# First version of a single-core gated GNN layer: pre-layernorm, precomputed node projection tables, a windowed edge pipeline with a general fallback, and the node update

A Trainium2 kernel in raw Bass, reviewed for correctness before it was run.

## The reference

~~~python
import numpy as np
import jax
import jax.numpy as jnp
def _softmax(x, axis=-1):
    return jax.nn.softmax(x, axis=axis)
def _gelu(x):
    return jax.nn.gelu(x, approximate=True)
def _silu(x):
    return jax.nn.silu(x)
def _sigmoid(x):
    return jax.nn.sigmoid(x)
def _layernorm(x, axis=-1, eps=1e-05):
    m = jnp.mean(x, axis=axis, keepdims=True)
    v = jnp.var(x, axis=axis, keepdims=True)
    return (x - m) / jnp.sqrt(v + eps)
def _scatter_add(tgt, idx, src, axis=0):
    return tgt.at[idx].add(src)
def _segment_sum(src, seg, n):
    return jax.ops.segment_sum(src, seg, n)
kernel_name = 'mk_gnn_preln_d1_gnn_r8_b1e2e4'
def setup_inputs(seed: int=0):
    np.random.seed(seed)
    _w = jnp.asarray
    def _rec_inputs():
        import jax
        import jax.numpy as jnp
        _gk = jax.random.key(seed)
        x = -0.000202 + 1 * jax.random.normal(jax.random.fold_in(_gk, 1), (6250, 128), jnp.float32)
        src = jax.random.randint(jax.random.fold_in(_gk, 2), (200000,), 0, 6250, jnp.int32)
        dst = jax.random.randint(jax.random.fold_in(_gk, 3), (200000,), 0, 6250, jnp.int32)
        _o = jnp.argsort(dst, stable=True)
        src = src[_o]
        dst = dst[_o]
        edge_attr_64 = 0.000196303 + 1.00016 * jax.random.normal(jax.random.fold_in(_gk, 11), (200000, 64), jnp.float32)
        return (x, src, dst, edge_attr_64)
    x, src, dst, edge_attr_64 = _rec_inputs()
    def _L0_gnn_setup():
        import jax, jax.numpy as jnp
        import numpy as np
        N, E = (6250, 50000)
        NODE_DIM, EDGE_DIM = (128, 64)
        MSG_IN = 2 * NODE_DIM + EDGE_DIM
        key = jax.random.key(seed)
        ks = jax.random.split(key, 12)
        h = jax.random.normal(ks[0], (N, NODE_DIM), dtype=jnp.float32)
        edge_index = jax.random.randint(ks[1], (2, E), 0, N, dtype=jnp.int64)
        e = jax.random.normal(ks[2], (E, EDGE_DIM), dtype=jnp.float32)
        def lin(k, fan_in, fan_out):
            bound = 1.0 / np.sqrt(fan_in)
            k1, k2 = jax.random.split(k)
            w = jax.random.uniform(k1, (fan_in, fan_out), minval=-bound, maxval=bound, dtype=jnp.float32)
            b = jax.random.uniform(k2, (fan_out,), minval=-bound, maxval=bound, dtype=jnp.float32)
            return (w, b)
        w1, b1 = lin(ks[3], MSG_IN, NODE_DIM)
        w2, b2 = lin(ks[4], NODE_DIM, NODE_DIM)
        wg, bg = lin(ks[5], MSG_IN, NODE_DIM)
        wu, bu = lin(ks[6], 2 * NODE_DIM, NODE_DIM)
        return {'h': h, 'edge_index': edge_index, 'e': e, 'w1': w1, 'b1': b1, 'w2': w2, 'b2': b2, 'wg': wg, 'bg': bg, 'wu': wu, 'bu': bu}
    _L0_gnn_all = _L0_gnn_setup()
    _L0_gnn_in = {k: v for k, v in _L0_gnn_all.items() if k in ('w1', 'b1', 'w2', 'b2', 'wg', 'bg', 'wu', 'bu')}
    del _L0_gnn_all
    return {'x': x, 'src': src, 'dst': dst, 'edge_attr_64': edge_attr_64, 'L0_gnn_w1': _L0_gnn_in['w1'], 'L0_gnn_b1': _L0_gnn_in['b1'], 'L0_gnn_w2': _L0_gnn_in['w2'], 'L0_gnn_b2': _L0_gnn_in['b2'], 'L0_gnn_wg': _L0_gnn_in['wg'], 'L0_gnn_bg': _L0_gnn_in['bg'], 'L0_gnn_wu': _L0_gnn_in['wu'], 'L0_gnn_bu': _L0_gnn_in['bu']}
def reference(x, src, dst, edge_attr_64, L0_gnn_w1, L0_gnn_b1, L0_gnn_w2, L0_gnn_b2, L0_gnn_wg, L0_gnn_bg, L0_gnn_wu, L0_gnn_bu):
    import jax
    import jax.numpy as jnp
    def _L0_gnn_ref(h, edge_index, e, w1, b1, w2, b2, wg, bg, wu, bu):
        import jax, jax.numpy as jnp
        import numpy as np
        N, E = (6250, 50000)
        NODE_DIM, EDGE_DIM = (128, 64)
        MSG_IN = 2 * NODE_DIM + EDGE_DIM
        src, dst = (edge_index[0], edge_index[1])
        msg_in = jnp.concatenate([h[src], h[dst], e], axis=-1)
        messages = jax.nn.silu(msg_in @ w1 + b1) @ w2 + b2
        gates = jax.nn.sigmoid(msg_in @ wg + bg)
        messages = messages * gates
        n = h.shape[0]
        agg = jax.ops.segment_sum(messages, dst, num_segments=n)
        deg = jax.ops.segment_sum(jnp.ones((dst.shape[0],), h.dtype), dst, num_segments=n)
        agg = agg / jnp.maximum(deg, 1.0)[:, None]
        h_new = jax.nn.silu(jnp.concatenate([h, agg], axis=-1) @ wu + bu)
        return h_new
    edge_index = jnp.stack([src, dst])
    h = jnp.maximum(_layernorm(x, axis=-1), 0.0)
    x = x + _L0_gnn_ref(h, edge_index, edge_attr_64, L0_gnn_w1, L0_gnn_b1, L0_gnn_w2, L0_gnn_b2, L0_gnn_wg, L0_gnn_bg, L0_gnn_wu, L0_gnn_bu)
    return x
_drawn_inputs = setup_inputs
def setup_inputs(seed=0):
    import zlib
    import numpy as np
    out = dict(_drawn_inputs(seed))
    spreads = {}
    factors = {'edge_attr_64': 8.0,
     'L0_gnn_w1': 5.781,
     'L0_gnn_b1': 8.0,
     'L0_gnn_w2': 6.419,
     'L0_gnn_b2': 8.0,
     'L0_gnn_wg': 8.0,
     'L0_gnn_bg': 26.633,
     'L0_gnn_bu': 3.366}
    for name, (base, spread) in spreads.items():
        noise = np.random.default_rng([zlib.crc32(name.encode()), seed]).standard_normal(out[name].shape)
        drawn = base * np.exp(spread * noise) if base else spread * noise
        out[name] = jnp.asarray(drawn.astype(out[name].dtype))
    for name, factor in factors.items():
        out[name] = (out[name] * factor).astype(out[name].dtype)
    return out
~~~

## The kernel

A first version; none has passed the check yet.

The kernel normalises the nodes, projects them once through the source and destination parts of `w1` and `wg`, and stores the results as two DRAM tables. It then streams the sorted edges in 196 chunks of 1024. Source rows are gathered. Destination rows come from a 64-node window through a one-hot block stacked under the edge features, so one matmul yields both parts. Messages and degrees are summed per window in PSUM and added into `sums`, and a flag selects a slower general path if any chunk leaves its window. A last block forms the means, applies the update weights and adds the residual.

~~~python
import concourse.bass as bass
from concourse import mybir
from contextlib import ExitStack
N, E, D, ED = 6250, 200000, 128, 64
P = 128
TILES = 8
HALF = TILES // 2
CHUNK = TILES * P
CHUNKS = -(-E // CHUNK)
REPEATED = CHUNKS * CHUNK - E
ROUNDS = CHUNKS // 2
WINDOW = 64
LAST_BASE = N - WINDOW
NTILES = -(-N // P)
NODE_REPEATED = NTILES * P - N
WIDE = 512
WIDES = -(-N // WIDE)
NPAD = WIDES * WIDE
FOREIGN = -1.0e6
EPS = 1e-5
GROUP = 7
NGROUPS = NTILES // GROUP
assert CHUNKS % 2 == 0 and NTILES % GROUP == 0
def node_start(t):
    return min(t * P, N - P)
def gnn_program(nc, x, src_ch, dst_rows, dst_cols, dst_first, e_ch, w1, b1, w2, b2, wg, bg, wu, bu, out):
    fp32, bf16, i32 = mybir.dt.float32, mybir.dt.bfloat16, mybir.dt.int32
    ALU = mybir.AluOpType
    ACT = mybir.ActivationFunctionType
    AX = mybir.AxisListType.X
    ds = bass.ds
    src_table = nc.dram_tensor("src_table", [N, 2 * D], fp32, kind="Internal").ap()
    dst_table = nc.dram_tensor("dst_table", [N, 2 * D], fp32, kind="Internal").ap()
    src_rows2 = src_ch.rearrange("c p t -> (c p) t")
    e_rows = e_ch.rearrange("c f n -> (c f) n")
    ctx = ExitStack()
    with ctx:
        def sb(name, shape, dt=fp32):
            return ctx.enter_context(nc.sbuf_tensor(name, shape, dt))
        def pb(name, shape):
            return ctx.enter_context(nc.psum_tensor(name, shape, fp32))
        def sem(name):
            return ctx.enter_context(nc.semaphore(name))
        xs = sb("xs", [P, NTILES, D])
        hT = sb("hT", [P, NTILES, P])
        sums = sb("sums", [P, 2, NPAD])
        h = sums[:, 0, 0:NTILES * D].rearrange("p (t d) -> p t d", d=D)
        squares = sums[:, 1, 0:NTILES * D].rearrange("p (t d) -> p t d", d=D)
        stat = sb("stat", [P, 3, NTILES])
        w_node = sb("w_node", [P, 4 * D])
        bias_dst = sb("bias_dst", [P, 2 * D])
        bias_up = sb("bias_up", [P, D])
        w2_sb = sb("w2_sb", [P, D])
        wu_sb = sb("wu_sb", [P, 2, D])
        b2_all = sb("b2_all", [P, 2, D])
        b2_parts = sb("b2_parts", [P, HALF, D], bf16)
        ident = sb("ident", [P, P])
        ones_bf = sb("ones_bf", [P, P], bf16)
        ones = sb("ones", [P, P])
        iota_i = sb("iota_i", [P, WIDE], i32)
        iota_f = sb("iota_f", [P, WIDE])
        row_i = sb("row_i", [P, 1], i32)
        row_f = sb("row_f", [P, 1])
        dcol_i = sb("dcol_i", [P, CHUNKS * TILES], i32)
        dcol = sb("dcol", [P, CHUNKS * TILES])
        drel = sb("drel", [P, CHUNKS * TILES])
        first_i = sb("first_i", [P, CHUNKS], i32)
        base_i = sb("base_i", [P, CHUNKS], i32)
        base_f = sb("base_f", [P, CHUNKS])
        own_node = sb("own_node", [P, CHUNKS])
        outside = sb("outside", [P, 2])
        flag_i = sb("flag_i", [1, 1], i32)
        lhs = [sb(f"lhs{k}", [P, CHUNK]) for k in range(2)]
        rhs = [sb(f"rhs{k}", [P, 2 * D]) for k in range(2)]
        dst_row = [sb(f"dst_row{k}", [P, CHUNK], i32) for k in range(2)]
        idx = [sb(f"idx{k}", [P, TILES], i32) for k in range(2)]
        gath = [sb(f"gath{k}", [P, TILES, 2 * D]) for k in range(2)]
        z = [sb(f"z{k}", [P, HALF, 2 * D]) for k in range(2)]
        sig = [sb(f"sig{k}", [P, HALF, 2 * D]) for k in range(2)]
        act_in = [sb(f"a{k}", [P, HALF, D]) for k in range(2)]
        act_T = [sb(f"aT{k}", [P, HALF * P]) for k in range(2)]
        msg = [sb(f"msg{k}", [P, HALF, D]) for k in range(2)]
        hot = [sb(f"hot{k}", [P, TILES, WINDOW]) for k in range(2)]
        hot_bf = [sb(f"hot_bf{k}", [P, TILES, WINDOW], bf16) for k in range(2)]
        stage = [gath[k // 4].rearrange("p t c -> p (t c)")[:, (k % 4) * 512:(k % 4 + 1) * 512] for k in range(8)]
        zp = [pb(f"zp{k}", [P, HALF * 2 * D]) for k in range(2)]
        tp = pb("tp", [P, 512])
        mp = [pb(f"mp{k}", [P, 512]) for k in range(2)]
        sp_ = pb("sum_p", [P, 512])
        x_in = sem("x_in")
        w_in = sem("w_in")
        d_in = sem("d_in")
        ready = sem("ready")
        iota_made = sem("iota_made")
        v = sem("v")
        centred = sem("centred")
        squared = sem("squared")
        var_done = sem("var_done")
        dev_done = sem("dev_done")
        h_done = sem("h_done")
        t_done = sem("t_done")
        ht_done = sem("ht_done")
        tab_done = sem("tab_done")
        staged_src = sem("staged_src")
        staged_dst = sem("staged_dst")
        stored = [sem(f"stored{k}") for k in range(8)]
        outside_done = sem("outside_done")
        outside_sum = sem("outside_sum")
        flag_done = sem("flag_done")
        N_W = 14
        with nc.Block() as block:
            @block.sync
            def _(sp):
                for g in range(NGROUPS):
                    t0, t1 = g * GROUP, (g + 1) * GROUP
                    whole = min(t1, N // P)
                    sp.dma_start(xs[:, t0:whole, :], x[t0 * P:whole * P, :].rearrange("(t p) d -> p t d", p=P)) \
                        .then_inc(x_in, 16)
                sp.dma_start(xs[:, NTILES - 1, :], x[N - P:N, :]).then_inc(x_in, 16)
                for t in range(NTILES):
                    skip = NODE_REPEATED if t == NTILES - 1 else 0
                    n0 = node_start(t)
                    sp.wait_ge(staged_src, t + 1)
                    sp.dma_start(src_table[n0 + skip:n0 + P, :], stage[t % 8][skip:P, 0:2 * D]).then_inc(stored[t % 8], 16)
                    sp.wait_ge(staged_dst, t + 1)
                    sp.dma_start(dst_table[n0 + skip:n0 + P, :], stage[t % 8][skip:P, 2 * D:4 * D]) \
                        .then_inc(stored[t % 8], 16)
                for k in range(8):
                    sp.wait_ge(stored[k], 32 * len(range(k, NTILES, 8)))
            @block.gpsimd
            def _(pool):
                pool.memset(ident[:, :], 0.0).then_inc(iota_made, 1)
                pool.wait_ge(iota_made, 1)
                pool.affine_select(out=ident[:, :], in_=ident[:, :], compare_op=ALU.not_equal, fill=1.0,
                                   base=0, pattern=[[-1, P]], channel_multiplier=1).then_inc(ready, 1)
                pool.memset(ones_bf[:, :], 1.0).then_inc(ready, 1)
                pool.memset(ones[:, :], 1.0).then_inc(ready, 1)
                pool.iota(iota_i[:, :], pattern=[[1, WIDE]], base=0, channel_multiplier=0).then_inc(ready, 1)
                pool.iota(row_i[:, :], pattern=[[0, 1]], base=-WINDOW, channel_multiplier=1).then_inc(ready, 1)
                pool.memset(b2_parts[:, :, :], 0.0).then_inc(ready, 1)
            @block.scalar
            def _(act):
                for k, w in enumerate((w1, wg)):
                    act.dma_start(w_node[:, k * D:(k + 1) * D], w[0:D, :]).then_inc(w_in, 16)
                    act.dma_start(w_node[:, (2 + k) * D:(3 + k) * D], w[D:2 * D, :]).then_inc(w_in, 16)
                    for r in rhs:
                        act.dma_start(r[0:ED, k * D:(k + 1) * D], w[2 * D:2 * D + ED, :]).then_inc(w_in, 16)
                act.dma_start(bias_dst[:, 0:D], b1[None, :].to_broadcast([P, D])).then_inc(w_in, 16)
                act.dma_start(bias_dst[:, D:2 * D], bg[None, :].to_broadcast([P, D])).then_inc(w_in, 16)
                act.dma_start(bias_up[:, :], bu[None, :].to_broadcast([P, D])).then_inc(w_in, 16)
                act.dma_start(b2_all[:, 0, :], b2[None, :].to_broadcast([P, D])).then_inc(w_in, 16)
                act.dma_start(w2_sb[:, :], w2[:, :]).then_inc(w_in, 16)
                act.dma_start(wu_sb[:, :, :], wu.rearrange("(k p) d -> p k d", p=P)).then_inc(w_in, 16)
                act.dma_start(dcol_i[:, :], dst_cols[:, :]).then_inc(d_in, 16)
                act.dma_start(first_i[:, :], dst_first[:, :].to_broadcast([P, CHUNKS])).then_inc(d_in, 16)
                for g in range(NGROUPS):
                    act.wait_ge(centred, g + 1)
                    s = slice(g * GROUP, (g + 1) * GROUP)
                    nc.scalar.activation(squares[:, s, :], h[:, s, :], ACT.Square).then_inc(squared, 1)
                for g in range(NGROUPS):
                    act.wait_ge(var_done, g + 1)
                    s = slice(g * GROUP, (g + 1) * GROUP)
                    nc.scalar.activation(stat[:, 2, s], stat[:, 1, s], ACT.Sqrt).then_inc(dev_done, 1)
                for t in range(NTILES):
                    act.wait_ge(t_done, t + 1)
                    nc.scalar.copy(hT[:, t, :], tp[:, 0:P]).then_inc(ht_done, 1)
                    act.wait_ge(tab_done, t + 1)
                    if t >= 8:
                        act.wait_ge(stored[t % 8], 32 * (t // 8))
                    nc.scalar.copy(stage[t % 8][:, 0:2 * D], zp[t % 2][:, 0:2 * D]).then_inc(staged_src, 1)
            @block.vector
            def _(dve):
                links = [0]
                def link(ins):
                    links[0] += 1
                    ins.then_inc(v, 1)
                    dve.wait_ge(v, links[0])
                for g in range(NGROUPS):
                    dve.wait_ge(x_in, 16 * (NGROUPS + 1))
                    s = slice(g * GROUP, (g + 1) * GROUP)
                    link(nc.vector.tensor_reduce(stat[:, 0, s], xs[:, s, :], AX, ALU.add))
                    link(nc.vector.tensor_scalar(stat[:, 0, s], stat[:, 0, s], 1.0 / D, None, ALU.mult))
                    nc.vector.tensor_tensor(h[:, s, :], xs[:, s, :],
                                            stat[:, 0, s].unsqueeze(2).to_broadcast([P, GROUP, D]),
                                            ALU.subtract).then_inc(centred, 1)
                for g in range(NGROUPS):
                    dve.wait_ge(squared, g + 1)
                    s = slice(g * GROUP, (g + 1) * GROUP)
                    link(nc.vector.tensor_reduce(stat[:, 1, s], squares[:, s, :], AX, ALU.add))
                    nc.vector.tensor_scalar(stat[:, 1, s], stat[:, 1, s], 1.0 / D, EPS, ALU.mult, ALU.add) \
                        .then_inc(var_done, 1)
                    dve.wait_ge(dev_done, g + 1)
                    link(nc.vector.reciprocal(stat[:, 2, s], stat[:, 2, s]))
                    nc.vector.scalar_tensor_tensor(out=h[:, s, :], in0=h[:, s, :], scalar=0.0,
                                                   in1=stat[:, 2, s].unsqueeze(2).to_broadcast([P, GROUP, D]),
                                                   op0=ALU.max, op1=ALU.mult).then_inc(h_done, 1)
                dve.wait_ge(w_in, 16 * N_W)
                dve.wait_ge(ready, 6)
                dve.wait_ge(d_in, 32)
                link(nc.vector.tensor_scalar(base_f[:, :], first_i[:, :], float(LAST_BASE), None, ALU.min))
                nc.vector.tensor_copy(base_i[:, :], base_f[:, :])
                nc.vector.tensor_copy(iota_f[:, :], iota_i[:, :])
                link(nc.vector.tensor_copy(row_f[:, :], row_i[:, :]))
                nc.vector.tensor_scalar(own_node[:, :], base_f[:, :], row_f[:, 0:1], None, ALU.add)
                link(nc.vector.tensor_copy(dcol[:, :], dcol_i[:, :]))
                link(nc.vector.tensor_tensor(drel[:, :].rearrange("p (c t) -> p c t", t=TILES),
                                             dcol[:, :].rearrange("p (c t) -> p c t", t=TILES),
                                             base_f[:, :].unsqueeze(2).to_broadcast([P, CHUNKS, TILES]), ALU.subtract))
                lo = nc.vector.tensor_reduce(outside[:, 0:1], drel[:, :], AX, ALU.min)
                link(lo)
                link(nc.vector.tensor_reduce(outside[:, 1:2], drel[:, :], AX, ALU.max))
                link(nc.vector.tensor_scalar(outside[:, 0:1], outside[:, 0:1], 0.0, None, ALU.is_lt))
                nc.vector.tensor_scalar(outside[:, 1:2], outside[:, 1:2], float(WINDOW - 1), None, ALU.is_gt) \
                    .then_inc(outside_done, 1)
                c0 = (CHUNKS - 1) * TILES
                full, rest = REPEATED // P, REPEATED % P
                dve.wait_ge(v, links[0])
                for m in (drel, dcol):
                    link(nc.vector.memset(m[:, c0:c0 + full], FOREIGN))
                    if rest:
                        link(nc.vector.memset(m[0:rest, c0 + full:c0 + full + 1], FOREIGN))
                link(nc.vector.tensor_copy(b2_parts[0:1, 0, :], b2_all[0:1, 0, :]))
                for row in (WINDOW // 2, WINDOW):
                    r = slice(row, row + 1)
                    link(nc.vector.tensor_copy(b2_parts[r, 0, :], b2_all[r, 0, :]))
                    link(nc.vector.tensor_tensor(b2_all[r, 1, :], b2_all[r, 0, :], b2_parts[r, 0, :], ALU.subtract))
                    link(nc.vector.tensor_copy(b2_parts[r, 0, :], b2_all[r, 1, :]))
                r = slice(WINDOW, WINDOW + 1)
                link(nc.vector.tensor_tensor(b2_all[r, 0, :], b2_all[r, 1, :], b2_parts[r, 0, :], ALU.subtract))
                link(nc.vector.tensor_copy(b2_parts[r, 0, :], b2_all[r, 0, :]))
                for j in range(1, HALF):
                    link(nc.vector.tensor_copy(b2_parts[0:96, j, :], b2_parts[0:96, 0, :]))
                for t in range(NTILES):
                    dve.wait_ge(staged_src, t + 1)
                    nc.vector.tensor_tensor(stage[t % 8][:, 2 * D:4 * D], zp[t % 2][:, 2 * D:4 * D], bias_dst[:, :],
                                            ALU.add).then_inc(staged_dst, 1)
                dve.wait_ge(outside_sum, 1)
                nc.vector.tensor_copy(flag_i[:, :], mp[0][0:1, 0:1]).then_inc(flag_done, 1)
                dve.wait_ge(t_done, NTILES)
                nc.vector.memset(sums[:, :, :], 0.0)
            @block.tensor
            def _(pe):
                pe.wait_ge(ready, 6)
                pe.wait_ge(w_in, 16 * N_W)
                for t in range(NTILES):
                    if t % GROUP == 0:
                        pe.wait_ge(h_done, t // GROUP + 1)
                    if t >= 1:
                        pe.wait_ge(ht_done, t)
                    nc.tensor.transpose(tp[:, 0:P], h[:, t, :], ident[:, :]).then_inc(t_done, 1)
                    pe.wait_ge(ht_done, t + 1)
                    if t >= 2:
                        pe.wait_ge(staged_dst, t - 1)
                    nc.tensor.matmul(zp[t % 2][:, 0:512], hT[:, t, :], w_node[:, :], start=True, stop=True) \
                        .then_inc(tab_done, 1)
                pe.wait_ge(outside_done, 1)
                nc.tensor.matmul(mp[0][0:1, 0:1], outside[:, 0:1], ones[:, 0:1], start=True, stop=False)
                nc.tensor.matmul(mp[0][0:1, 0:1], outside[:, 1:2], ones[:, 0:1], start=False, stop=True) \
                    .then_inc(outside_sum, 1)
        lhs_in = [sem(f"lhs_in{k}") for k in range(2)]
        dst_in = [sem(f"dst_in{k}") for k in range(2)]
        idx_in = [sem(f"idx_in{k}") for k in range(2)]
        gathered = [sem(f"gathered{j}") for j in range(4)]
        opened = sem("opened")
        hotT_done = sem("hotT_done")
        hot_done = sem("hot_done")
        hot_bf_done = sem("hot_bf_done")
        z_done = sem("z_done")
        z_sum = sem("z_sum")
        sig_done = sem("sig_done")
        a_done = sem("a_done")
        tr_done = sem("tr_done")
        aT_done = sem("aT_done")
        w2_done = sem("w2_done")
        msg_done = sem("msg_done")
        added = sem("added")
        sums_done = sem("sums_done")
        g_start = sem("g_start")
        g_in = sem("g_in")
        g_rows = sem("g_rows")
        g_z = sem("g_z")
        g_zs = sem("g_zs")
        g_sig = sem("g_sig")
        g_a = sem("g_a")
        g_t = sem("g_t")
        g_aT = sem("g_aT")
        g_w2 = sem("g_w2")
        g_msg = sem("g_msg")
        g_hot = sem("g_hot")
        g_sum = sem("g_sum")
        g_v = sem("g_v")
        g_windows = sem("g_windows")
        gdst = dst_row[0][:, 0:TILES]
        iota_w = iota_f[:, :]
        hot_w = hot[1].rearrange("p t n -> p (t n)")[:, 0:WIDE]
        rel_w = [outside[:, 0:1], outside[:, 1:2]]
        def branches(eng, general, windowed):
            general_case = eng.value_load(flag_i[0:1, 0:1], min_val=0, max_val=2 * P)
            with eng.If(general_case > 0):
                general()
            with eng.Else():
                windowed()
            eng.nop()
        with nc.Block() as block:
            @block.sync
            def _(sp):
                def windowed():
                    def load(i, k, first):
                        c = 2 * i + k
                        if not first:
                            for j in (2 * k, 2 * k + 1):
                                sp.wait_ge(gathered[j], 64 * i)
                        sp.dma_start(idx[k][:, :], src_rows2[ds(c * P, P), :]).then_inc(idx_in[k], 16)
                        if not first:
                            sp.wait_ge(z_done, 2 * c - 2)
                        base = sp.value_load(base_i[0:1, ds(c, 1)], min_val=0, max_val=LAST_BASE)
                        sp.dma_start(dst_row[k][WINDOW:P, :], dst_rows[ds(c, 1), :].to_broadcast([WINDOW, CHUNK])) \
                            .then_inc(dst_in[k], 16)
                        sp.dma_start(rhs[k][WINDOW:P, :], dst_table[ds(base, WINDOW), :]).then_inc(lhs_in[k], 16)
                        sp.dma_start(lhs[k][0:ED, :], e_rows[ds(c * ED, ED), :]).then_inc(lhs_in[k], 16)
                    for k in range(2):
                        load(0, k, True)
                    with sp.Fori(1, ROUNDS) as i:
                        for k in range(2):
                            load(i, k, False)
                def general():
                    with sp.Fori(0, CHUNKS) as c:
                        sp.wait_ge(g_start, TILES * c + 1)
                        sp.dma_start(idx[0][:, :], src_rows2[ds(c * P, P), :]).then_inc(g_in, 16)
                        sp.dma_start(gdst, dst_cols[:, ds(c * TILES, TILES)]).then_inc(g_in, 16)
                        sp.dma_start(lhs[0][0:ED, :], e_rows[ds(c * ED, ED), :]).then_inc(g_in, 16)
                branches(sp, general, windowed)
            @block.gpsimd
            def _(pool):
                def gather(table, to, index):
                    return pool.indirect_dma_start(out=to, out_offset=None, in_=table[:, :],
                                                   in_offset=bass.IndirectOffsetOnAxis(ap=index, axis=0))
                def windowed():
                    def gathers(i, first):
                        for j in range(4):
                            k, h0 = j // 2, (j % 2) * HALF
                            if h0 == 0:
                                pool.wait_ge(idx_in[k], 16 * (i + 1))
                            if not first:
                                pool.wait_ge(z_sum, 4 * i + j - 3)
                            pool.sem_inc(opened, 1)
                            for t in range(h0, h0 + HALF):
                                pool.indirect_dma_start(
                                    out=gath[k][:, t, :], out_offset=None, in_=src_table[:, :],
                                    in_offset=bass.IndirectOffsetOnAxis(ap=idx[k][:, t:t + 1], axis=0)).then_inc(gathered[j], 16)
                    gathers(0, True)
                    with pool.Fori(1, ROUNDS) as i:
                        gathers(i, False)
                def general():
                    pool.sem_inc(g_start, 1)
                    with pool.Fori(0, CHUNKS) as c:
                        pool.wait_ge(g_in, 48 * (c + 1))
                        for t in range(TILES):
                            pool.wait_ge(g_start, TILES * c + t + 1)
                            pool.sem_inc(opened, 1)
                            gather(src_table, gath[0][:, 0, :], idx[0][:, t:t + 1]).then_inc(g_rows, 16)
                            gather(dst_table, gath[0][:, 1, :], gdst[:, t:t + 1]).then_inc(g_rows, 16)
                branches(pool, general, windowed)
            @block.scalar
            def _(act):
                def windowed():
                    def half(s, c, j, first):
                        b = j % 2
                        act.wait_ge(z_sum, s + 1)
                        if not first:
                            act.wait_ge(msg_done, s - 1)
                        nc.scalar.activation(sig[b][:, :, :], z[b][:, :, :], ACT.Sigmoid).then_inc(sig_done, 1)
                        if b == 0:
                            k = j // 2
                            act.wait_ge(hot_done, c + 1)
                            if not first:
                                act.wait_ge(added, 2 * c - 2)
                            nc.scalar.copy(hot_bf[k][:, :, :], hot[k][:, :, :]).then_inc(hot_bf_done, 1)
                        act.wait_ge(tr_done, s + 1)
                        if not first:
                            act.wait_ge(w2_done, s - 1)
                        nc.scalar.copy(act_T[b][:, :], tp[:, :]).then_inc(aT_done, 1)
                    for j in range(4):
                        half(j, j // 2, j, j < 2)
                    with act.Fori(1, ROUNDS) as i:
                        for j in range(4):
                            half(4 * i + j, 2 * i + j // 2, j, False)
                def general():
                    with act.Fori(0, CHUNKS) as c:
                        for t in range(TILES):
                            n = TILES * c + t + 1
                            act.wait_ge(g_zs, n)
                            nc.scalar.activation(sig[0][:, 0, :], z[0][:, 0, :], ACT.Sigmoid).then_inc(g_sig, 1)
                            act.wait_ge(g_t, n)
                            nc.scalar.copy(act_T[0][:, 0:P], tp[:, 0:P]).then_inc(g_aT, 1)
                branches(act, general, windowed)
            @block.vector
            def _(dve):
                def windowed():
                    def hot_rows(c, k, round_end, first):
                        dve.wait_ge(dst_in[k], 16 * round_end)
                        if not first:
                            dve.wait_ge(z_done, 2 * c - 2)
                        nc.vector.tensor_scalar(lhs[k][WINDOW:P, :], dst_row[k][WINDOW:P, :],
                                                own_node[WINDOW:P, ds(c, 1)], None, ALU.is_equal) \
                            .then_inc(hotT_done, 1)
                    def hot_cols(c, k, first):
                        if not first:
                            dve.wait_ge(added, 2 * c - 2)
                            dve.wait_ge(hot_bf_done, c - 1)
                        nc.vector.tensor_tensor(
                            hot[k][:, :, :], iota_f[:, 0:WINDOW].unsqueeze(1).to_broadcast([P, TILES, WINDOW]),
                            drel[:, ds(c * TILES, TILES)].unsqueeze(2).to_broadcast([P, TILES, WINDOW]),
                            ALU.is_equal).then_inc(hot_done, 1)
                    def z_add(s, j, round_end, first):
                        b = j % 2
                        dve.wait_ge(z_done, s + 1)
                        dve.wait_ge(gathered[j], 64 * round_end)
                        if not first:
                            dve.wait_ge(sig_done, s - 1)
                            dve.wait_ge(a_done, s - 1)
                        nc.vector.tensor_tensor(
                            z[b][:, :, :], zp[b][:, :].rearrange("p (t c) -> p t c", t=HALF),
                            gath[j // 2][:, b * HALF:(b + 1) * HALF, :], ALU.add).then_inc(z_sum, 1)
                    def a_mul(s, j, first):
                        b = j % 2
                        dve.wait_ge(sig_done, s + 1)
                        if not first:
                            dve.wait_ge(tr_done, s - 1)
                        nc.vector.tensor_tensor(act_in[b][:, :, :], z[b][:, :, 0:D], sig[b][:, :, 0:D],
                                                ALU.mult).then_inc(a_done, 1)
                    def gate(s, j, first):
                        b = j % 2
                        dve.wait_ge(w2_done, s + 1)
                        dve.wait_ge(sig_done, s + 1)
                        if not first:
                            dve.wait_ge(added, s - 1)
                        nc.vector.tensor_tensor(msg[b][:, :, :], mp[b][:, :].rearrange("p (t c) -> p t c", t=HALF),
                                                sig[b][:, :, D:2 * D], ALU.mult).then_inc(msg_done, 1)
                    def add_window(c):
                        dve.wait_ge(added, 2 * c + 2)
                        base = dve.value_load(base_i[0:1, ds(c, 1)], min_val=0, max_val=LAST_BASE)
                        to = sums[:, :, ds(base, WINDOW)]
                        if not (isinstance(c, int) and c == 0):
                            dve.wait_ge(sums_done, c)
                        nc.vector.tensor_tensor(to, to, sp_[:, 0:2 * WINDOW].rearrange("p (k n) -> p k n", k=2),
                                                ALU.add).then_inc(sums_done, 1)
                    def steps(i, first=False, last=False):
                        for j in range(4):
                            s, c = 4 * i + j, 2 * i + j // 2
                            ahead = j == 1 or (j == 3 and not last)
                            z_add(s, j, i + 1, first and j < 2)
                            if ahead:
                                hot_rows(c + 1, (j // 2 + 1) % 2, i + 1 + j // 2, first and j == 1)
                            if not (first and j == 0):
                                gate(s - 1, (j - 1) % 4, first and j <= 2)
                            a_mul(s, j, first and j < 2)
                            if j % 2 and not (first and j == 1):
                                add_window(c - 1)
                            if ahead:
                                hot_cols(c + 1, (j // 2 + 1) % 2, first and j == 1)
                    hot_rows(0, 0, 1, True)
                    hot_cols(0, 0, True)
                    steps(0, first=True)
                    with dve.Fori(1, ROUNDS - 1) as i:
                        steps(i)
                    steps(ROUNDS - 1, last=True)
                    gate(4 * ROUNDS - 1, 3, False)
                    add_window(CHUNKS - 1)
                def general():
                    with dve.Fori(0, CHUNKS) as c:
                        for t in range(TILES):
                            n = TILES * c + t + 1
                            dve.wait_ge(g_z, n)
                            dve.wait_ge(g_rows, 32 * n)
                            nc.vector.tensor_tensor(z[0][:, 1, :], zp[0][:, 0:2 * D], gath[0][:, 0, :], ALU.add) \
                                .then_inc(g_v, 1)
                            dve.wait_ge(g_v, (WIDES + 2) * (n - 1) + 1)
                            nc.vector.tensor_tensor(z[0][:, 0, :], z[0][:, 1, :], gath[0][:, 1, :], ALU.add) \
                                .then_inc(g_zs, 1)
                            dve.wait_ge(g_sig, n)
                            nc.vector.tensor_tensor(act_in[0][:, 0, :], z[0][:, 0, 0:D], sig[0][:, 0, 0:D], ALU.mult) \
                                .then_inc(g_a, 1)
                            dve.wait_ge(g_w2, n)
                            nc.vector.tensor_tensor(msg[0][:, 0, :], mp[0][:, 0:D], sig[0][:, 0, D:2 * D], ALU.mult) \
                                .then_inc(g_msg, 1)
                            nc.vector.tensor_copy(rel_w[0], dcol[:, ds(c * TILES + t, 1)]).then_inc(g_v, 1)
                            with dve.Fori(0, WIDES) as w:
                                done = (WIDES + 2) * (n - 1) + 2 + w
                                dve.wait_ge(g_v, done)
                                nc.vector.tensor_scalar(hot_w, iota_w, rel_w[0], None, ALU.is_equal).then_inc(g_hot, 1)
                                dve.wait_ge(g_hot, WIDES * (n - 1) + w + 1)
                                nc.vector.tensor_scalar(rel_w[0], rel_w[0], -float(WIDE), None, ALU.add).then_inc(g_v, 1)
                                dve.wait_ge(g_sum, WIDES * (n - 1) + w + 1)
                                to = sums[:, 0, ds(w * WIDE, WIDE)]
                                nc.vector.tensor_tensor(to, to, zp[1][:, 0:WIDE], ALU.add)
                                to = sums[:, 1, ds(w * WIDE, WIDE)]
                                nc.vector.tensor_tensor(to, to, zp[1][:, WIDE:2 * WIDE], ALU.add)
                            nc.vector.tensor_copy(rel_w[1], rel_w[0]).then_inc(g_start, 1)
                branches(dve, general, windowed)
            @block.tensor
            def _(pe):
                def bias(to, width):
                    nc.tensor.matmul(to, ones_bf[:, :], b2_parts.rearrange("p t d -> p (t d)")[:, 0:width],
                                     start=True, stop=True, skip_group_check=True)
                def windowed():
                    def transposes(s, j, first):
                        pe.wait_ge(a_done, s + 1)
                        if not first:
                            pe.wait_ge(aT_done, s)
                        for t in range(HALF):
                            last = nc.tensor.transpose(tp[:, t * P:(t + 1) * P], act_in[j % 2][:, t, :], ident[:, :])
                        last.then_inc(tr_done, 1)
                    def z_products(s, c, j, round_end, first):
                        k, b = j // 2, j % 2
                        if b == 0:
                            pe.wait_ge(lhs_in[k], 32 * round_end)
                            pe.wait_ge(hotT_done, c + 1)
                        if not first:
                            pe.wait_ge(z_sum, s - 1)
                        for t in range(HALF):
                            e0 = (b * HALF + t) * P
                            last = nc.tensor.matmul(zp[b][:, t * 2 * D:(t + 1) * 2 * D], lhs[k][:, e0:e0 + P],
                                                    rhs[k][:, :], start=(t % 2 == 0), stop=True, skip_group_check=True)
                        last.then_inc(z_done, 1)
                    def w2_products(s, j, first):
                        b = j % 2
                        pe.wait_ge(aT_done, s + 1)
                        if not first:
                            pe.wait_ge(msg_done, s - 1)
                        bias(mp[b][:, :], HALF * D)
                        for t in range(HALF):
                            last = nc.tensor.matmul(mp[b][:, t * D:(t + 1) * D], act_T[b][:, t * P:(t + 1) * P],
                                                    w2_sb[:, :], start=False, stop=True, skip_group_check=True)
                        last.then_inc(w2_done, 1)
                    def add_messages(s, c, j, first):
                        k, b = j // 2, j % 2
                        pe.wait_ge(msg_done, s + 1)
                        if b == 0:
                            pe.wait_ge(hot_done, c + 1)
                            pe.wait_ge(hot_bf_done, c + 1)
                            if not first:
                                pe.wait_ge(sums_done, c)
                        for t in range(HALF):
                            nc.tensor.matmul(sp_[:, 0:WINDOW], msg[b][:, t, :], hot[k][:, b * HALF + t, :],
                                             start=(b == 0 and t == 0), stop=True, skip_group_check=True)
                        for t in range(HALF):
                            last = nc.tensor.matmul(sp_[:, WINDOW:2 * WINDOW], ones_bf[:, :],
                                                    hot_bf[k][:, b * HALF + t, :],
                                                    start=False, stop=True, skip_group_check=True)
                        last.then_inc(added, 1)
                    def steps(i, first):
                        for j in range(4):
                            s, c = 4 * i + j, 2 * i + j // 2
                            if not (first and j == 0):
                                transposes(s - 1, (j - 1) % 4, first and j == 1)
                            z_products(s, c, j, i + 1, first and j < 2)
                            if not (first and j == 0):
                                w2_products(s - 1, (j - 1) % 4, first and j <= 2)
                            if not (first and j < 2):
                                add_messages(s - 2, c - 1, (j - 2) % 4, first and j < 4)
                    steps(0, True)
                    with pe.Fori(1, ROUNDS) as i:
                        steps(i, False)
                    s = 4 * ROUNDS
                    transposes(s - 1, 3, False)
                    w2_products(s - 1, 3, False)
                    add_messages(s - 2, CHUNKS - 1, 2, False)
                    add_messages(s - 1, CHUNKS - 1, 3, False)
                def general():
                    with pe.Fori(0, CHUNKS) as c:
                        pe.wait_ge(g_in, 48 * (c + 1))
                        for t in range(TILES):
                            n = TILES * c + t + 1
                            pe.wait_ge(g_start, n)
                            nc.tensor.matmul(zp[0][:, 0:2 * D], lhs[0][0:ED, t * P:(t + 1) * P], rhs[0][0:ED, :],
                                             start=True, stop=True).then_inc(g_z, 1)
                            pe.wait_ge(g_a, n)
                            nc.tensor.transpose(tp[:, 0:P], act_in[0][:, 0, :], ident[:, :]).then_inc(g_t, 1)
                            pe.wait_ge(g_aT, n)
                            bias(mp[0][:, 0:D], D)
                            nc.tensor.matmul(mp[0][:, 0:D], act_T[0][:, 0:P], w2_sb[:, :], start=False, stop=True,
                                             skip_group_check=True) \
                                .then_inc(g_w2, 1)
                            pe.wait_ge(g_msg, n)
                            pe.sem_inc(g_windows, 1)
                            with pe.Fori(0, WIDES) as w:
                                pe.wait_ge(g_hot, WIDES * (n - 1) + w + 1)
                                nc.tensor.matmul(zp[1][:, 0:WIDE], msg[0][:, 0, :], hot_w, start=True, stop=True)
                                nc.tensor.matmul(zp[1][:, WIDE:2 * WIDE], ones[:, :], hot_w, start=True, stop=True) \
                                    .then_inc(g_sum, 1)
                branches(pe, general, windowed)
        degree_done = sem("degree_done")
        share_done = sem("share_done")
        mean_done = sem("mean_done")
        silu_done = sem("silu_done")
        up_done = sem("up_done")
        biased = sem("biased")
        gated = sem("gated")
        final_done = sem("final_done")
        out_stored = [sem(f"out_stored{k}") for k in range(4)]
        QUADS = -(-NTILES // 4)
        u_in = [z[k].rearrange("p t c -> p (t c)")[:, 0:512] for k in range(2)]
        u_sig = [sig[k].rearrange("p t c -> p (t c)")[:, 0:512] for k in range(2)]
        u_out = [gath[k // 4].rearrange("p t c -> p (t c)")[:, (k % 4) * 512:(k % 4 + 1) * 512] for k in range(4)]
        up = [mp[0], mp[1]]
        with nc.Block() as block:
            @block.vector
            def _(dve):
                part = NPAD // 4
                for q in range(4):
                    s = slice(q * part, (q + 1) * part)
                    nc.vector.tensor_scalar(sums[:, 1, s], sums[:, 1, s], 1.0, None, ALU.max).then_inc(degree_done, 1)
                    dve.wait_ge(degree_done, q + 1)
                    nc.vector.reciprocal(sums[:, 1, s], sums[:, 1, s]).then_inc(share_done, 1)
                    dve.wait_ge(share_done, q + 1)
                    nc.vector.tensor_tensor(sums[:, 0, s], sums[:, 0, s], sums[:, 1, s], ALU.mult) \
                        .then_inc(mean_done, 1)
                for q in range(QUADS):
                    b, tiles = q % 2, min(4, NTILES - 4 * q)
                    w = tiles * D
                    dve.wait_ge(up_done, q + 1)
                    if q >= 2:
                        dve.wait_ge(final_done, q - 1)
                        dve.wait_ge(gated, q - 1)
                    nc.vector.tensor_tensor(u_in[b][:, 0:w].rearrange("p (t d) -> p t d", d=D),
                                            up[b][:, 0:w].rearrange("p (t d) -> p t d", d=D),
                                            bias_up[:, :].unsqueeze(1).to_broadcast([P, tiles, D]),
                                            ALU.add).then_inc(biased, 1)
                    dve.wait_ge(gated, q + 1)
                    if q >= 4:
                        dve.wait_ge(out_stored[q % 4], 16 * (q // 4))
                    nc.vector.tensor_tensor(u_sig[b][:, 0:w], u_in[b][:, 0:w], u_sig[b][:, 0:w], ALU.mult) \
                        .then_inc(silu_done, 1)
                    dve.wait_ge(silu_done, q + 1)
                    nc.vector.tensor_tensor(u_out[q % 4][:, 0:w], u_sig[b][:, 0:w],
                                            xs[:, 4 * q:4 * q + tiles, :].rearrange("p t d -> p (t d)"),
                                            ALU.add).then_inc(final_done, 1)
            @block.scalar
            def _(act):
                for q in range(QUADS):
                    b, w = q % 2, min(4, NTILES - 4 * q) * D
                    act.wait_ge(biased, q + 1)
                    if q >= 2:
                        act.wait_ge(final_done, q - 1)
                    nc.scalar.activation(u_sig[b][:, 0:w], u_in[b][:, 0:w], ACT.Sigmoid).then_inc(gated, 1)
            @block.tensor
            def _(pe):
                for q in range(QUADS):
                    b, tiles = q % 2, min(4, NTILES - 4 * q)
                    if q >= 2:
                        pe.wait_ge(biased, q - 1)
                    for t in range(4 * q, 4 * q + tiles):
                        n0 = node_start(t)
                        pe.wait_ge(mean_done, min(4, (n0 + P - 1) // (NPAD // 4) + 1))
                        o = up[b][:, (t % 4) * D:(t % 4 + 1) * D]
                        nc.tensor.matmul(o, hT[:, t, :], wu_sb[:, 0, :], start=True, stop=True, skip_group_check=True)
                        last = nc.tensor.matmul(o, sums[:, 0, n0:n0 + P], wu_sb[:, 1, :], start=False, stop=True,
                                                skip_group_check=True)
                    last.then_inc(up_done, 1)
            @block.sync
            def _(sp):
                for q in range(QUADS):
                    tiles = min(4, NTILES - 4 * q)
                    sp.wait_ge(final_done, q + 1)
                    if tiles == 4:
                        sp.dma_start(out[4 * q * P:4 * (q + 1) * P, :].rearrange("(t p) d -> p t d", p=P),
                                     u_out[q % 4][:, :].rearrange("p (t d) -> p t d", d=D)).then_inc(out_stored[q % 4], 16)
                    else:
                        sp.dma_start(out[N - P + NODE_REPEATED:N, :], u_out[q % 4][NODE_REPEATED:P, 0:D]) \
                            .then_inc(out_stored[q % 4], 16)
                for k in range(4):
                    sp.wait_ge(out_stored[k], 16 * len(range(k, QUADS, 4)))
def kernel(**inputs):
    import numpy as np
    import concourse.bacc as bacc
    from concourse.bass_utils import run_bass_kernel_spmd as run
    edge = np.concatenate([np.arange((CHUNKS - 1) * CHUNK), np.arange(E - CHUNK, E)])
    src = np.asarray(inputs["src"])[edge].reshape(CHUNKS, TILES, P)
    dst = np.asarray(inputs["dst"])[edge].reshape(CHUNKS, TILES, P)
    e = np.asarray(inputs["edge_attr_64"])[edge].reshape(CHUNKS, CHUNK, ED)
    arrays = {
        "x": inputs["x"],
        "src_ch": src.transpose(0, 2, 1),
        "dst_rows": dst.reshape(CHUNKS, CHUNK),
        "dst_cols": dst.transpose(2, 0, 1).reshape(P, CHUNKS * TILES),
        "dst_first": dst[:, 0, 0].reshape(1, CHUNKS),
        "e_ch": e.transpose(0, 2, 1),
        **{k: inputs["L0_gnn_" + k] for k in ("w1", "b1", "w2", "b2", "wg", "bg", "wu", "bu")},
    }
    nc = bacc.Bacc("TRN2", target_bir_lowering=False, num_devices=1)
    args, maps = [], {}
    for name, a in arrays.items():
        a = np.ascontiguousarray(a)
        maps[f"in_{name}"] = a
        args.append(nc.dram_tensor(f"in_{name}", a.shape, mybir.dt.from_np(a.dtype), kind="ExternalInput").ap())
    args.append(nc.dram_tensor("out", (N, D), mybir.dt.float32, kind="ExternalOutput").ap())
    gnn_program(nc, *args)
    return run(nc, [maps], core_ids=[0]).results[0]["out"]
~~~

## The check

The check is the build for the chip, then a run in the instruction-level simulator with its race detector on. The run must end, and the outputs must be finite and agree with the reference within bounds. The ways it can end:

A. it passes
B. a data race: two accesses to the same memory (SBUF, PSUM or DRAM) that nothing orders, a PSUM bank conflict among them
C. a semaphore race: a wait that different increments can meet, or an increment or clear that is not ordered with a wait and can change what the wait sees
D. deadlock or hang: instructions wait on each other for ever, whether the build finds the cycle, the simulator stops, or the run times out
E. NaN or inf turns up in an output or on the way
F. wrong values: finite, but they differ from the reference by more than the check allows
G. a read of memory that was never written or still holds another tile's data, or an access out of bounds
H. the build refuses the kernel: no space, an operand or instruction that the hardware rules do not allow, or a check of the builder such as low-precision accumulation
I. the chip stops the program with an error

## The review, before the run

**Space.** The SBUF tensors add up to about 208,400 bytes per partition, the largest being `sums` (53,248) and `xs` and `hT` (25,088 each). The Trainium skill's SBUF page leaves about 208 KiB, or 212,992 bytes, so this fits with some 4.5 KB spare. PSUM is exactly full: `zp` takes 4 banks, `tp` 1, `mp` 2 and `sum_p` 1. About 78 semaphores are used.

**Which branch runs.** `dst` is sorted with mean degree 32, so 1024 edges span about 33 nodes against a window of 64. The last chunk starts near node 6218 and its base is clamped to 6186, so `drel` stays within 0..63. The flag is 0 and `windowed()` runs. `general()` only has to build.

**First block.**
- `N_W = 14` matches 8 weight loads plus 6 others. `ready` reaches 6, `x_in` 128 and `d_in` 32, and every wait on these asks for the full count.
- `zp[t % 2]` is reused after `staged_dst >= t - 1`. That implies `staged_src`, because DVE waits for ACT first, so ACT and DVE never read one bank together.
- A stage slot is refilled after `stored[t % 8] >= 32 * (t // 8)`. The next store on that slot cannot be issued before this wait, so partial counts cannot satisfy it.
- Table rows: tiles 0–47 cover 0..6143. The last tile skips 22 rows and covers 6144..6249. There is no overlap and no hole.
- `sums` aliases `h` and `squares`. Its memset waits for `t_done` 49, after the last transpose of `h`.

**Edge pipeline, buffer reuse (s = half step, c = chunk).**
- `lhs`, `rhs` and `dst_row` are refilled after `z_done >= 2c-2`, when both halves of chunk c-2 are done.
- `idx` is refilled after `gathered[2k]` and `gathered[2k+1]` reach `64*i`. `gath` is refilled after `z_sum >= 4i+j-3`.
- `z` is protected by `sig_done` and `a_done >= s-1`, and `sig` by `msg_done >= s-1`.
- `act_in` is protected by `tr_done`, `act_T` by `w2_done`, `msg` by `added`, and `hot` by `added` and `hot_bf_done`.
- PSUM: `zp` waits on `z_sum`, `tp` on `aT_done`, `mp` on `msg_done`, and `sp_` on `sums_done >= c`. Each has one writer and one reader that alternate.

**Progress.** PE runs transposes(s-1), z(s), w2(s-1), add(s-2). DVE runs z_add(s), at odd j hot_rows(c+1), then gate(s-1), a_mul(s), and at odd j add_window(c-1) and hot_cols(c+1). The tightest wait is hot_cols(c+1) at s = 2c+1. It needs `added >= 2c`, which is add(s-2) in the same PE step. That needs only gate(s-2), issued one DVE step earlier. `hot_done` ends at 196, `added` at 392 and `sums_done` at 196. Peeling the last round keeps `ds(c + 1)` within 195.

**Written bits.** In `sp_` only the first message matmul starts. It clears the bank, so the first degree matmul overwrites and the later ones add. In `zp`, `start=(t % 2 == 0)` clears each bank once, so the odd tile overwrites. This agrees with the Trainium skill's PSUM page. The bias matmul covers all 512 columns of `mp` before accumulation.

**Layouts and numerics.** Edge t*128+p is used consistently in `src_ch`, `dst_cols`, `e_ch` and the `lhs` columns. The 704 repeated edges are 5 whole tiles plus 64 partitions, and FOREIGN removes them from both sums and degrees. `b2` is split into three bf16 parts on rows 0, 32 and 64, with every other row zeroed. The remaining data path is fp32, apart from the exact 0/1 degree counts.

**Last block.** `mean_done` is indexed by the quarter that holds the last column. `up`, `u_in`, `u_sig` and `u_out` each have a matching wait. The final tile stores rows 6144..6249 only.

**Least trust.** The code relies on the builder in three places. One is the pointer scalar `own_node[WINDOW:P, ds(c, 1)]`, whose address is held in a register. Another is the number of register expressions in the DVE loop. The third is that the end of a `Block` waits for unsignalled writes such as the `sums` memset and `base_i`. None of these shows a visible contradiction.

A 0.63, B 0.07, C 0.03, D 0.05, E 0.01, F 0.04, G 0.03, H 0.13, I 0.01

Forecast: A

## The result

The version passed the check.

## Why

No earlier try and no run with a part left out is shown. The single pass confirms the result; the ordering below comes from reading the code.

**Progress.** For s = 2c+1, DVE's step s runs `add_window(c - 1)`, which waits for `added` at 2c. That count comes from PE's add(s-2).

In PE's step s, add(s-2) stands after transposes(s-1), z(s) and w2(s-1). Apart from loads and gathers, these need z_add(s-1), a_mul(s-1), hot_cols(c) and ACT's half(s-1). The add itself needs gate(s-2). All of that DVE work stands in steps up to s-1, so the wait can be met.

A small slip would close a cycle. With `add_window(c)` at the same place, DVE would wait in step s for add(s). That add needs gate(s), which stands later, in DVE's step s+1.

**The window sum in PSUM.** Consecutive windows of 64 nodes overlap, since a chunk spans about 33 nodes. PE's `pe.wait_ge(sums_done, c)` stands before chunk c's first write to `sp_`. Therefore `added` at 2c+2 already implies that chunk c-1 has landed in `sums`, and DVE's own `sums_done` wait repeats this order. Without the PE wait, the next chunk could overwrite `sp_` while DVE still read it.

**Accumulation bits.** `start=(b == 0 and t == 0)` clears the `sp_` bank once per chunk. A start on the first degree matmul would clear the message bits too. The second half's first message matmul would then overwrite the first half's sums. In the last block each tile's two matmuls are adjacent, so a later tile's start finds the earlier pair complete.

**Round counts.** For j = 3, `hot_rows` receives `i + 1 + j // 2`, which is i+2, because chunk 2i+2 belongs to the next round. With i+1 the wait would already be met by the previous load. DVE would then read `dst_row[0]` unordered with the new DMA.

**Stage slots.** Each slot takes two stores of 16. ACT waits for `32 * (t // 8)` before it refills the slot. A factor of 16 would let it overwrite a slot with a store still in flight.

**Repeated edges.** The 704 repeats are five columns of 128 plus 64 rows, and the `FOREIGN` memsets cover exactly those. They stand after the `outside` reductions. Placed before them, they would make the minimum negative and select `general()`. Left out, they would count 704 edges twice.

**Not settled.** With mean degree 32, a chunk cannot plausibly leave 64 nodes, so `windowed()` is taken to be the branch that ran; no printed output says so. `general()` was built, but its execution counts as not run. The numerical margin and the run time are not shown.

## On a chip

The Trainium skill's page "ScalarE: Activation LUTs" gives table error budgets of 40 ULP for sigmoid and 65536 ULP for sqrt, and nothing shown says whether the simulator reproduces those errors. The margin to the bounds on a chip is therefore open, as is the run time, and no run of the general branch is shown.

## The review in hindsight

The forecast was right. The decisive step was the count over the pipeline: each reuse of a buffer was matched to the half step that last read it. The DVE and PE orders were then laid side by side to check that the wait taken as the tightest is met by earlier work.

One step was looser than it reads. The review calls `hot_cols(c+1)` "the tightest wait" and says that add(s-2), which it waits for, "needs only gate(s-2)". In `steps`, `add_window(c - 1)` stands before `hot_cols` and waits for the same count, so it stops DVE first.

PE also reaches add(s-2) only after transposes(s-1), z(s) and w2(s-1), of which the first and the last depend on ACT's half(s-1). Those inputs come from earlier DVE steps, so the conclusion holds, but the review did not trace that part.

The three places it named as least trusted rest on the builder. The passed build and run showed no fault there.

## What to carry to other kernels

In a software pipeline over several engines, write each engine's order within one step and check that every wait depends on no work of the waiting engine that stands after it in that engine's own order, including all that stands before the signalling instruction on the other engine. Where several sums share a PSUM bank, count which matmul clears the bits and whether any other sum is still open. For a load that runs a round ahead, check the wait's round number against the chunk it serves. A pass covers only the branch that the data select.
